# A change to a kernel

A Trainium2 kernel in raw Bass. Each change is traced through the code before it is run; then its result is given, and at the end why.

## The inputs

From the reference program:

~~~python
kernel_name = 'mk_adj_ffn_d1_adj_512_3ea8b1'
~~~

The reference program's inputs, by name, type and shape:

~~~text
x: float32 [128, 64, 512]
adj: float32 [64, 64]
L0_gnn_w_qkv: float32 [512, 1536]
L0_gnn_w_proj: float32 [512, 512]
L0_gnn_b_proj: float32 [512]
L0_gnn_ln_gamma: float32 [512]
L0_gnn_ln_beta: float32 [512]
L0_ffn_gfc1_w: float32 [512, 512]
L0_ffn_gfc1_b: float32 [512]
L0_ffn_gfc2_w: float32 [8, 512]
L0_ffn_gfc2_b: float32 [8]
L0_ffn_W1: float32 [2048, 512]
L0_ffn_b1: float32 [2048]
L0_ffn_W2: float32 [512, 2048]
L0_ffn_b2: float32 [512]
L0_ffn_ln_g: float32 [512]
L0_ffn_ln_b: float32 [512]
L0_ffn_tv_W1: float32 [8, 2048, 512]
L0_ffn_tv_b1: float32 [8, 2048]
L0_ffn_tv_W2: float32 [8, 512, 2048]
L0_ffn_tv_b2: float32 [8, 512]
L0_ffn_tv_ln_g: float32 [8, 512]
L0_ffn_tv_ln_b: float32 [8, 512]
~~~

## The kernel

This version passes the check below. Parts that the changes do not touch are left out, as marked.

~~~python
from contextlib import ExitStack
import concourse.bass as bass
import numpy as np
from concourse import mybir
P = 128
GRAPHS, NODES, D = 128, 64, 512
F, E, H = 2048, 8, 8
HD = D // H
TOK = GRAPHS * NODES
KD = D // P
EPS = 1e-5
LN_MERGE = 0.03
# ... lines 13 to 19 left out
MAT = F * D
HROW = MAT // 2
GB = 32
GROUPS = GRAPHS // GB
GT = GB * NODES
PR = GT // P
# ... lines 26 to 47 left out
class Step:
    def __init__(self, j, par):
        self.j, self.par = j, par
        self.n = 2 * j + par
    def __add__(self, k):
        q = self.par + k
        return Step(self.j + q // 2, q % 2)
    def exists(self):
        return not isinstance(self.n, int) or self.n >= 0
ST = 256
NST = TOK // ST
TI = ST // P
CUT_E = E * MAT // NST // P
CUT_B = MAT // NST // P
CUT = CUT_E + CUT_B
def attend(nc, t, keep):
    gate_sum = keep["gate_sum"]
    ident = keep["ident"]
    with ExitStack() as ctx:
# ... lines 67 to 70 left out
        wqkv = sb("wqkv", [P, KD, 3 * D])
        wproj = sb("wproj", [P, KD, D])
        gfc1 = sb("gfc1", [P, KD, D])
        gfc1_b = sb("gfc1_b", [P, KD])
        bproj = sb("bproj", [P, D])
        gamma = sb("gamma", [P, D])
        beta = sb("beta", [P, D])
        adj = sb("adj", [P, NODES])
        mask = sb("mask", [P, NODES])
        power = sb("power", [P, TI])
        x_in = sb("x_in", [P, 2, TI, D])
        x_res = sb("x_res", [P, TI, D])
        n1 = sb("n1", [P, TI, D])
        n1T = sb("n1T", [P, KD, ST])
        qkT = sb("qkT", [P, 2, 2 * KD, ST])
        v = sb("v", [P, 2, TI, D])
# ... lines 87 to 90 left out
        probs = sb("probs", [P, TI, 2, H // 2, P])
        probsT = sb("probsT", [P, TI, H, P])
        oT = sb("oT", [P, TI, KD, P])
        o2 = sb("o2", [P, TI, D])
        ln = sb("ln", [P, TI, D])
        x1 = sb("x1", [P, TI, D])
        n2 = sb("n2", [P, TI, D])
# ... lines 98 to 102 left out
        st_x, ag_x, rs_x = sb("st_x", [P, TI, 6]), sb("ag_x", [P, TI, 2]), sb("rs_x", [P, TI])
        ve_x = sb("ve_x", [P, TI])
        st_y, ag_y, rs_y = sb("st_y", [P, 2 * TI, 6]), sb("ag_y", [P, 2 * TI, 2]), sb("rs_y", [P, 2 * TI])
        ve_y = sb("ve_y", [P, 2 * TI])
# ... lines 107 to 110 left out
        rest_added = sem("rest_added")
        x_loaded = [sem("x_loaded0"), sem("x_loaded1")]
        res_loaded = sem("res_loaded")
        x_filled, y_filled, z_filled = sem("x_filled"), sem("y_filled"), sem("z_filled")
        x_emptied = sem("x_emptied")
        y_emptied_act, y_emptied_dve = sem("y_emptied_act"), sem("y_emptied_dve")
# ... lines 117 to 120 left out
        var_y, rstd_y = sem("var_y"), sem("rstd_y")
        x1_ready, n2_ready = sem("x1_ready"), sem("n2_ready")
# ... lines 123 to 136 left out
        XU, YU, ZU = 8, 10, 4
        Y_ORDER = ["S0", "S1", "P0a", "P0b", "O0", "P1a", "P1b", "R0", "O1", "R1"]
        Y_DVE = [u[0] in "SR" for u in Y_ORDER]
        NDVE = sum(Y_DVE)
        def yi(name):
            return Y_ORDER.index(name)
        def y_free(pe, s, k, needed=None):
            if needed is not None:
# ... lines 145 to 147 left out
                pe.wait_ge(y_emptied_act, s.n * (YU - NDVE) + rank)
# ... lines 149 to 152 left out
            if not ps.exists():
                return
            rank = sum(1 for i in range(prev + 1) if Y_DVE[i] == Y_DVE[prev])
            if Y_DVE[prev]:
                wait_apart(pe, y_emptied_dve, ps.n * NDVE + rank, consts_in, 16 * NCONST)
            else:
                wait_apart(pe, y_emptied_act, ps.n * (YU - NDVE) + rank, consts_in, 16 * NCONST)
        def bank_y(k):
            return ps_y[:, k % 2, :]
        def act_rank(name):
            return sum(1 for i in range(yi(name) + 1) if not Y_DVE[i])
        def dve_rank(name):
            return sum(1 for i in range(yi(name) + 1) if Y_DVE[i])
        xt = t["x"].rearrange("(s i p) d -> s p i d", i=TI, p=P)
        x1t = t["x1"].rearrange("(s i p) d -> s p i d", i=TI, p=P)
        n2t = t["n2"].rearrange("(s i p) d -> s p i d", i=TI, p=P)
        n2Tt = t["n2T"].rearrange("k p (s c) -> s p k c", c=ST)
        def tile_of(dram, s):
# ... lines 171 to 179 stand in the diff
            body(Step(NST // 2 - 1, 1), False, False)
            after()
        NCONST = 9
        with nc.Block() as block:
            @block.sync
            def _(sp):
                def load_x(s):
                    q = s + (-2)
                    if q.exists():
                        sp.wait_ge(n1_ready, q.n + 1)
                    sp.dma_start(x_in[:, s.par], tile_of(xt, s)).then_inc(x_loaded[s.par], 16)
                def load_whole(s, m):
                    for src, at, n in ((t[f"tvW{m + 1}"], 0, CUT_E), (t[f"W{m + 1}"], CUT_E, CUT_B)):
                        src = src.rearrange("(s p c) -> s p c", p=P, c=n)
                        sp.dma_start(whole[:, m, at:at + n], src[bass.ds(s.n, 1)].rearrange("s p c -> (s p) c")
                                     ).then_inc(whole_in[m], 16)
                def store_parts(s, m):
                    wait_apart(sp, low_cut[m], s.n + 1, zero_set, 1)
                    for c in range(PAIRS):
                        sp.dma_start(rows_e[m][bass.ds(c * E * BLOCKS_E + s.n, 1)].rearrange("a h p c -> (a h) p c"),
                                     part[T_PART[c]][:, m, 0:CUT_E]).then_inc(parts_stored[m], 16)
                    for k in range(3):
                        sp.dma_start(rows_b[m][bass.ds((BASE_ROW + k) * BLOCKS_B + s.n, 1)
                                               ].rearrange("a h p c -> (a h) p c"),
                                     part[k][:, m, CUT_E:CUT]).then_inc(parts_stored[m], 16)
                def store_n2T(s):
                    sp.wait_ge(z_emptied, ZU * s.n + 2)
# ... lines 207 to 216 stand in the diff
                    for dst, src in ((wqkv, "wqkv"), (gfc1, "gfc1T"), (wproj, "wproj")):
                        sp.dma_start(dst[:], t[src].rearrange("(k p) n -> p k n", p=P)).then_inc(consts_in, 16)
                    sp.dma_start(gfc1_b[:], t["gfc1_b"]).then_inc(consts_in, 16)
                    for dst, src in ((bproj, "bproj"), (gamma, "gamma"), (beta, "beta")):
                        sp.dma_start(dst[:], t[src].partition_broadcast(P)).then_inc(consts_in, 16)
                    for h in range(2):
                        sp.dma_start(adj[64 * h:64 * h + 64, :], t["adj"]).then_inc(consts_in, 16)
                    load_x(Step(0, 1))
                    for m in range(2):
                        load_whole(Step(0, 0), m)
                    sp.wait_ge(zero_set, 1)
                    for m in (1, 2):
                        for row in range(KROWS):
                            if row % HALF >= BASE_ROW + 3:
                                dst = t[f"s{m}"][row * HROW:(row + 1) * HROW].rearrange("(p a c) -> p a c", p=P, c=512)
                                sp.dma_start(dst, zero[:].unsqueeze(1).broadcast_to([P, dst.shape[1], 512])
                                             ).then_inc(zero_stored, 16)
# ... lines 234 to 242 stand in the diff
                    q = s + (-1)
                    if q.exists():
                        store_x1(q)
# ... lines 246 to 251 stand in the diff
                def after():
                    end = Step(NST // 2 - 1, 1)
                    store_n2T(end + (-1))
                    store_x1(end)
                    store_n2(end)
                    store_n2T(end)
                    sp.wait_ge(n2T_stored, 16 * NST)
                    sp.wait_ge(x1_stored, 16 * NST)
                    sp.wait_ge(n2_stored, 16 * NST)
                    sp.wait_ge(zero_stored, 16 * 2 * 2 * (HALF - BASE_ROW - 3))
                    for m in range(2):
                        sp.wait_ge(parts_stored[m], STORES * NST)
                run(sp, body, before, after)
            @block.tensor
            def _(pe):
                def x_fill(s, k):
# ... lines 268 to 270 left out
                    elif q.exists():
# ... lines 272 to 284 left out
                    else:
                        i = k - 6
                        for c in range(KD):
                            last = pe.matmul(bank[:], n1T[:, c, i * P:(i + 1) * P], wqkv[:, c, 2 * D:3 * D],
                                             start=(c == 0), stop=(c == KD - 1))
                    last.then_inc(x_filled, 1)
                def y_fill(s, name):
                    k, i = yi(name), int(name[1])
                    y_free(pe, s, k, {"O": f"P{i}b", "R": f"O{i}"}.get(name[0]))
                    bank = bank_y(k)
                    if name[0] == "S":
# ... lines 296 to 298 left out
                        for at in range(0, ST, NODES):
                            g = at // NODES
                            out_rows = slice(NODES * (g % 2), NODES * (g % 2) + NODES)
# ... lines 302 to 319 left out
                    else:
                        for c in range(KD):
                            last = pe.matmul(bank[:], oT[:, i, c, :], wproj[:, c, :],
                                             start=(c == 0), stop=(c == KD - 1))
                    last.then_inc(y_filled, 1)
                def z_fill(s, k):
                    if not s.exists():
                        return
                    q, prev = (s, k - 2) if k >= 2 else (s + (-1), k + 2)
                    if k == 2:
                        pe.wait_ge(z_emptied, ZU * s.n + 2)
                    elif q.exists():
# ... lines 332 to 338 stand in the diff
                        for m in range(2):
                            ch = 2 * (k - 2) + m
                            for c in range(KD):
                                last = pe.matmul(bank[:, m * ST:(m + 1) * ST], gfc1[:, c, ch * P:(ch + 1) * P],
                                                 n2T[:, c, :], start=(c == 0), stop=(c == KD - 1))
                    last.then_inc(z_filled, 1)
                def before():
                    pe.wait_ge(consts_in, 16 * NCONST)
# ... lines 347 to 381 stand in the diff
                def x_empty(s, k):
                    act.wait_ge(x_filled, XU * s.n + k + 1)
                    bank = ps_x[:, k % 4, :]
                    if k < 2:
                        dst = n1T[:, :, k * P:(k + 1) * P]
                        src = bank.rearrange("p (c n) -> p c n", n=P)
                    elif k < 6:
                        dst = qkT[:, s.par, 2 * (k - 2):2 * (k - 2) + 2, :]
                        src = bank.rearrange("p (c n) -> p c n", n=ST)
                    else:
                        dst, src = v[:, s.par, k - 6, :], bank
                    nc.scalar.activation(dst, src, ACT.Copy).then_inc(x_emptied, 1)
                def y_empty(s, name):
                    k, i = yi(name), int(name[1])
                    act.wait_ge(y_filled, YU * s.n + k + 1)
                    src = bank_y(k).rearrange("p (c n) -> p c n", n=P)
                    if name[0] == "P":
                        h = (H // 2) * (name[2] == "b")
                        dst = probsT[:, i, h:h + 4, :]
                    else:
                        dst = oT[:, i]
                    nc.scalar.activation(dst, src, ACT.Copy).then_inc(y_emptied_act, 1)
                def exponent(s, i):
                    act.wait_ge(shifted, TI * s.n + i + 1)
                    nc.scalar.activation(scores[:, i], scores[:, i], ACT.Exp).then_inc(exp_done, 1)
                def z_empty(s, k):
                    if not s.exists():
                        return
                    q = s + (-1)
                    act.wait_ge(z_filled, ZU * s.n + k + 1)
                    bank = ps_z[:, k % 2, :]
                    if k < 2:
                        if k == 0 and q.exists():
                            act.wait_ge(n2T_stored, 16 * (q.n + 1))
                        nc.scalar.activation(n2T[:, :, k * P:(k + 1) * P], bank.rearrange("p (c n) -> p c n", n=P),
                                             ACT.Copy).then_inc(z_emptied, 1)
                        return
                    if q.exists():
                        act.wait_ge(gate_summed, 2 * q.n + k - 1)
                    for m in range(2):
                        ch = 2 * (k - 2) + m
                        last = nc.scalar.activation(gate_h[:, k - 2, m, :], bank[:, m * ST:(m + 1) * ST], ACT.Relu,
                                                    bias=gfc1_b[:, ch:ch + 1])
                    last.then_inc(z_emptied, 1)
                def cut_high(s, m):
                    act.wait_ge(whole_in[m], 32 * (s.n + 1))
                    q = s + (-1)
                    if q.exists():
                        act.wait_ge(parts_stored[m], STORES * (q.n + 1))
                    nc.scalar.activation(part[0][:, m, :], whole[:, m, :], ACT.Copy).then_inc(high_cut[m], 1)
                def cut_mid(s, m):
                    act.wait_ge(high_off[m], s.n + 1)
                    nc.scalar.activation(part[1][:, m, :], whole[:, m, :], ACT.Copy).then_inc(mid_cut[m], 1)
                def before():
                    act.wait_ge(consts_in, 16 * NCONST)
# ... lines 437 to 477 stand in the diff
                        count[0] += 1
                        ins.then_inc(dve_link, 1)
                        if by_stats:
                            wait_apart(dve, dve_link, base + count[0], consts_in, 16 * NCONST)
                        else:
                            dve.wait_ge(dve_link, base + count[0])
                    return link, count
                def normalise(s, base):
                    link, count = linker(base)
                    q = s + (-1)
                    dve.wait_ge(x_loaded[s.par], 16 * (s.j + 1))
                    for i in range(TI):
                        last = nc.vector.bn_stats(st_x[:, i, :], x_in[:, s.par, i, :])
                    link(last, True)
                    for i in range(TI):
                        last = nc.vector.bn_aggr(ag_x[:, i, :], st_x[:, i, :])
                    link(last)
                    if q.exists():
                        dve.wait_ge(rstd_x, q.n + 1)
                    nc.vector.tensor_scalar(ve_x[:], ag_x[:, :, 1], EPS, None, ALU.add).then_inc(var_x, 1)
                    dve.wait_ge(rstd_x, s.n + 1)
                    if q.exists():
                        dve.wait_ge(x_filled, XU * q.n + 2)
                    for i in range(TI):
                        last = nc.vector.tensor_scalar(n1[:, i, :], x_in[:, s.par, i, :], ag_x[:, i, 0:1],
                                                       rs_x[:, i:i + 1], ALU.subtract, ALU.mult)
                    last.then_inc(n1_ready, 1)
                    assert count[0] == L_LINKS
                def softmax_shift(s, i, link):
                    q = s + (-1)
                    dve.wait_ge(y_filled, YU * s.n + yi(f"S{i}") + 1)
                    if q.exists():
                        dve.wait_ge(probs_ready, 2 * q.n + i + 1)
                    nc.vector.scalar_tensor_tensor(
                        out=scores[:, i], in0=bank_y(yi(f"S{i}")).rearrange("p (h m) -> p h m", h=H),
                        scalar=float(HD) ** -0.5, in1=mask[:].unsqueeze(1).broadcast_to([P, H, NODES]),
                        op0=ALU.mult, op1=ALU.add).then_inc(y_emptied_dve, 1)
                    dve.wait_ge(y_emptied_dve, NDVE * s.n + dve_rank(f"S{i}"))
                    link(nc.vector.tensor_reduce(top[:, i, :], scores[:, i], AX.X, ALU.max))
                    nc.vector.tensor_tensor(scores[:, i], scores[:, i],
                                            top[:, i, :].unsqueeze(2).broadcast_to([P, H, NODES]),
                                            ALU.subtract).then_inc(shifted, 1)
                def softmax_total(s, i, link):
                    dve.wait_ge(exp_done, TI * s.n + i + 1)
                    link(nc.vector.tensor_reduce(total[:, i, :], scores[:, i], AX.X, ALU.add))
                    nc.vector.reciprocal(inv[:, i, :], total[:, i, :]).then_inc(inv_ready, 1)
                def gate_total(s, k):
                    if not s.exists():
                        return
                    dve.wait_ge(z_emptied, ZU * s.n + k + 1)
                    nc.vector.tensor_reduce(
# ... lines 529 to 564 stand in the diff
                                            ALU.subtract).then_inc(high_off[m], 1)
                def cut_low(s, m):
                    dve.wait_ge(mid_cut[m], s.n + 1)
                    nc.vector.tensor_tensor(part[2][:, m, :], whole[:, m, :], part[1][:, m, :],
                                            ALU.subtract).then_inc(low_cut[m], 1)
                def before():
                    nc.vector.memset(zero[:], 0.0).then_inc(zero_set, 1)
                    nc.vector.memset(power[:], -0.5).then_inc(consts_set, 1)
                    nc.vector.memset(probs[:], 0.0).then_inc(consts_set, 1)
                    dve.wait_ge(consts_in, 16 * NCONST)
                    nc.vector.tensor_scalar(mask[:], adj[:], 0.0, NEG, ALU.is_equal, ALU.mult).then_inc(consts_set, 1)
                    dve.wait_ge(consts_set, 3)
                    normalise(Step(0, 0), 0)
# ... lines 578 to 615 stand in the diff
                run(dve, body, before, after)
            @block.gpsimd
            def _(pool):
                def power_x(s):
                    pool.wait_ge(var_x, s.n + 1)
                    if (s + (-1)).exists():
                        pool.wait_ge(n1_ready, s.n)
                    nc.gpsimd.tensor_tensor(rs_x[:], ve_x[:], power[:], ALU.pow).then_inc(rstd_x, 1)
                def scale(s, i):
                    q = s + (-1)
                    pool.wait_ge(inv_ready, TI * s.n + i + 1)
                    if q.exists():
                        pool.wait_ge(y_filled, YU * q.n + yi("P1" + "ab"[i]) + 1)
                    for g in range(2):
                        r = slice(g * NODES, (g + 1) * NODES)
                        for tile in range(TI):
                            hs = slice(tile * (H // 2), (tile + 1) * (H // 2))
                            last = nc.gpsimd.tensor_tensor(
# ... lines 634 to 668 stand in the diff
            return ctx.enter_context(nc.sbuf_tensor(name, shape, dt))
        def sem(name):
            return ctx.enter_context(nc.semaphore(name))
        fc2 = sb("fc2", [P, KD, P])
        fc2_b = sb("fc2_b", [P, 1])
        sel = sb("sel", [P, 8])
        sel9 = sb("sel9", [E + 1, 2])
        g = sb("g", [P, GRAPHS])
        rest = sb("g_rest", [P, GRAPHS])
        part = [sb(f"g_part{k}", [P, GRAPHS], BF16) for k in range(3)]
        mix = sb("g_mix", [P, 2, GRAPHS])
        tvb1 = sb("tvb1", [E + 1, F])
        lnp = sb("lnp", [E, 2, D])
        lnq = sb("lnq", [E, 2, D])
        lnr = sb("lnr", [P, 2, D])
# ... lines 684 to 688 left out
        with nc.Block() as block:
            @block.sync
            def _(sp):
                def load(dst, src):
                    sp.dma_start(dst, src).then_inc(loaded, 16)
                    nload[0] += 1
                sp.wait_ge(cleared, 3)
# ... lines 696 to 703 left out
                load(tvb1[E:E + 1, :], t["b1"].unsqueeze(0))
                load(keep["tvb2"][0:E, :], t["tvb2"])
                load(keep["tvb2"][E:E + 1, :], t["b2"].unsqueeze(0))
# ... lines 707 to 712 left out
            def _(dve):
# ... lines 714 to 717 left out
                count = [0]
                def link(ins):
                    count[0] += 1
                    ins.then_inc(cut, 1)
                    dve.wait_ge(cut, count[0])
                link(nc.vector.tensor_tensor(lnp[:], lnp[:], lnq[:], ALU.subtract))
                dve.wait_ge(filled, 1)
                link(nc.vector.tensor_scalar(g[:], ps[:, 0, 0:GRAPHS], 1.0 / NODES, fc2_b[:, 0:1],
                                             ALU.mult, ALU.add))
                link(nc.vector.tensor_scalar(g9[:], g[0:E + 1, :], sel9[:, 0:1], sel9[:, 1:2],
                                             ALU.mult, ALU.add))
                link(nc.vector.tensor_copy(part[0][:], g[:]))
                link(nc.vector.tensor_tensor(rest[:], g[:], part[0][:], ALU.subtract))
                link(nc.vector.tensor_copy(part[1][:], rest[:]))
                link(nc.vector.tensor_tensor(part[2][:], rest[:], part[1][:], ALU.subtract))
                for half in range(2):
                    one = sel[:, 4 * half + 3:4 * half + 4]
                    link(nc.vector.tensor_scalar(mix[:, 0, :], part[0][:], sel[:, 4 * half:4 * half + 1], one,
                                                 ALU.mult, ALU.add))
                    link(nc.vector.scalar_tensor_tensor(out=mix[:, 1, :], in0=part[1][:],
                                                        scalar=sel[:, 4 * half + 1:4 * half + 2],
                                                        in1=mix[:, 0, :], op0=ALU.mult, op1=ALU.add))
                    link(nc.vector.scalar_tensor_tensor(
                        out=gblk[:, :, half, :], in0=part[2][:].rearrange("p (g b) -> p g b", b=GB),
                        scalar=sel[:, 4 * half + 2:4 * half + 3],
                        in1=mix[:, 1, :].rearrange("p (g b) -> p g b", b=GB), op0=ALU.mult, op1=ALU.add))
                for m in range(2):
                    dve.wait_ge(filled, 2 + m)
                    link(nc.vector.scalar_tensor_tensor(out=lnw[:, m, :], in0=ps[:, 1 + m, :], scalar=LN_MERGE,
                                                        in1=lnr[:, m, :], op0=ALU.mult, op1=ALU.add))
# ... lines 748 to 768 left out
def feed(nc, t, keep):
    gblk, g9, b1m, lnw, ident = keep["gblk"], keep["g9"], keep["b1m"], keep["lnw"], keep["ident"]
    tvb2 = keep["tvb2"]
    with ExitStack() as ctx:
# ... lines 773 to 779 left out
        acc = sb("acc", [P, PR, D])
# ... lines 781 to 786 left out
        x_row = sb("x_row", [P, 2, 2, D])
        st, ag = sb("st_f", [P, PR, 6]), sb("ag_f", [P, PR, 2])
        ve, rs, shift = sb("ve_f", [P, PR]), sb("rs_f", [P, PR]), sb("shift_f", [P, PR])
        power = sb("power_f", [P, PR])
# ... lines 791 to 799 left out
        power_set = sem("power_set")
# ... lines 801 to 821 left out
        def all_groups(engine, group):
            group(0, True, False)
            with engine.Fori(1, GROUPS - 1) as g:
# ... lines 825 to 829 left out
        n2t = t["n2"].rearrange("(a i p) d -> a p i d", i=4, p=P)
        x1t = t["x1"].rearrange("(a i p) d -> a p i d", i=2, p=P)
        yt = t["y"].rearrange("(a i p) d -> a p i d", i=2, p=P)
        with nc.Block() as block:
            @block.sync
            def _(sp):
                def unit(u, src, at):
                    for k in range(4):
                        sp.wait_ge(merged, 8 * u + 2 * k + 2)
                        sp.dma_start(pieces[:, k, :], src[bass.ds(at + k, 1)].rearrange("a p c -> (a p) c")
                                     ).then_inc(piece_in[k], 16)
                with sp.Fori(0, GROUPS) as g:
                    with sp.Fori(0, FT) as f:
# ... lines 843 to 848 left out
            def _(pe):
                def merge(u, second, q):
# ... lines 851 to 853 left out
                    for r in range(16):
                        if second:
                            at = ((q % 2) * 16 + r) * P
                        else:
                            at = (r % 8) * D + ((q % 2) * 2 + r // 8) * P
# ... lines 859 to 868 left out
                def free_first(g, f, k):
                    before = dve_base(g, f) - (INIT if isinstance(f, int) and f == 0 else 0)
                    pe.wait_ge(work_dve, before - 4 + k + 1)
# ... lines 872 to 950 left out
                def group(g, first, last):
                    wait_apart(pe, nT_loaded, 16 * (g + 1), power_set, 1)
                    tile(g, 0, 1)
                    with pe.Fori(1, FT - 1) as f:
# ... lines 955 to 961 left out
            def keep(eng, copy, u, second, s, q, done):
                eng.wait_ge(merged, 8 + 8 * u + q + 1)
                bank = ps_m[:, q % 2, :]
                if second:
                    src = bank.rearrange("p (r h b) -> p b h r", r=16, h=2)
                    dst = slot[:, s, :].rearrange("p (b h r) -> p b h r", b=GB, h=2)[:, :, :, 16 * q:16 * q + 16]
                    last = copy(dst, src)
                else:
                    for m in range(2):
                        c = 2 * (q % 2) + m
                        src = bank[:, 512 * m:512 * (m + 1)].rearrange("p (r h b) -> p b h r", r=8, h=2)
                        dst = slot[:, s, :].rearrange("p (k b h r) -> p k b h r", k=KD, b=GB, h=2)[
                            :, c, :, :, 8 * (q // 2):8 * (q // 2) + 8]
                        last = copy(dst, src)
                last.then_inc(done, 1)
            @block.scalar
            def _(act):
                def copy(dst, src):
                    return nc.scalar.activation(dst, src, ACT.Copy)
# ... lines 981 to 1001 left out
                def gates_of(g, is_first):
                    if not is_first:
                        act.wait_ge(merged, 8 + 8 * UNITS * g)
                    nc.scalar.activation(gnow[:].rearrange("p (h b) -> p h b", b=GB).unsqueeze(1),
                                         gblk[0:KROWS, bass.ds(g, 1)], ACT.Copy).then_inc(g_ready, 1)
                def tile(g, f, following, unfinished=False):
                    u = g * UNITS + f * 4
                    nc.scalar.activation(bnow[:].unsqueeze(1), b1m[:, bass.ds(f, 1), bass.ds(g * GB, GB)],
# ... lines 1010 to 1042 left out
                def group(g, first, last):
                    tile(g, 0, 1, not first)
                    with act.Fori(1, FT - 1) as f:
# ... lines 1046 to 1056 left out
            def _(dve):
                LINKS = 2 + PR
                def copy(dst, src):
                    return nc.vector.tensor_copy(dst, src)
                def keep_dve(u, second, s, q):
                    keep(dve, copy, u, second, s, q, kept_dve)
                def add_second(g, f, cd, q):
# ... lines 1064 to 1068 left out
                    nc.vector.tensor_tensor(part, ps_w[:, k % 4, :].rearrange("p (i d) -> p i d", d=256),
                                            part, ALU.add).then_inc(work_dve, 1)
                def second_bias(g):
                    def spread(i):
                        if i >= 2:
                            dve.wait_ge(work, init_index(g, i - 2))
                        for h in range(2):
                            last = nc.vector.tensor_copy(
                                gtok[:, i % 2, h * NODES:(h + 1) * NODES],
                                g9[:, bass.ds(g * GB + 2 * i + h, 1)].broadcast_to([E + 1, NODES]))
# ... lines 1079 to 1081 left out
                    for i in range(INIT):
                        dve.wait_ge(acc_in[i // 4], 16 * (g + 1))
                        dve.wait_ge(work, init_index(g, i))
                        nc.vector.tensor_tensor(acc[:, i, :], ps_w[:, i % 4, :], acc[:, i, :],
                                                ALU.add).then_inc(work_dve, 1)
                        if i + 2 < INIT:
                            spread(i + 2)
                def link(ins, g, k, by_stats=False):
                    ins.then_inc(link_f, 1)
                    if by_stats:
                        wait_apart(dve, link_f, g * LINKS + k, power_set, 1)
                    else:
                        dve.wait_ge(link_f, g * LINKS + k)
                def stats(g):
                    dve.wait_ge(work_dve, CREDIT + (g + 1) * DVE_G)
                    for i in range(PR):
                        ins = nc.vector.bn_stats(st[:, i, :], acc[:, i, :])
                    link(ins, g, 1, True)
                    for i in range(PR):
                        ins = nc.vector.bn_aggr(ag[:, i, :], st[:, i, :])
                    link(ins, g, 2)
                    nc.vector.tensor_scalar(ve[:], ag[:, :, 1], EPS, None, ALU.add).then_inc(var_f, 1)
                    dve.wait_ge(rstd_f, g + 1)
                    nc.vector.scalar_tensor_tensor(out=shift[:], in0=ag[:, :, 0], scalar=-1.0, in1=rs[:],
                                                   op0=ALU.mult, op1=ALU.mult).then_inc(shift_ready, 1)
                def scale_rows(g, rows):
                    for i in rows:
                        dve.wait_ge(normed, g * PR + i + 1)
                        link(nc.vector.tensor_tensor(acc[:, i, :], acc[:, i, :], lnw[:, 0, :], ALU.mult),
                             g, 3 + i)
                        nc.vector.tensor_tensor(acc[:, i, :], acc[:, i, :], lnw[:, 1, :], ALU.add).then_inc(scaled, 1)
# ... lines 1113 to 1134 left out
                def group(g, first, last):
                    tile(g, 0, 1, not first)
                    with dve.Fori(1, FT - 1) as f:
# ... lines 1138 to 1142 left out
                nc.vector.memset(power[:], -0.5).then_inc(power_set, 1)
# ... lines 1144 to 1149 left out
            def _(pool):
# ... lines 1151 to 1160 left out
                def group(g, first, last):
# ... lines 1162 to 1169 left out
                    nc.gpsimd.tensor_tensor(rs[:], ve[:], power[:], ALU.pow).then_inc(rstd_f, 1)
                    for i in range(PAIR):
# ... lines 1172 to 1174 left out
                        nc.gpsimd.tensor_tensor(x_row[:, b], acc[:, 2 * i:2 * i + 2, :], x_row[:, b],
                                                ALU.add).then_inc(y_ready, 1)
# ... lines 1177 to 1191 left out
def graph_ffn(nc, t):
    with ExitStack() as ctx:
        def sb(name, shape, dt=F32):
            return ctx.enter_context(nc.sbuf_tensor(name, shape, dt))
        keep = {
# ... lines 1197 to 1201 left out
            "lnw": sb("lnw", [P, 2, D]),
            "tvb2": sb("tvb2", [E + 1, D]),
        }
        ident_in = ctx.enter_context(nc.semaphore("ident_in"))
        with nc.Block() as block:
            @block.sync
            def _(sp):
                sp.dma_start(keep["ident"][:], t["ident"]).then_inc(ident_in, 16)
                sp.wait_ge(ident_in, 16)
# ... lines 1211 to 1213 left out
def kernel(**inputs):
# ... lines 1215 to 1217 left out
    def rows_of(w, matrix):
        n = w.shape[0]
        if matrix == 1:
            return w.reshape(n, F // 64, 2, 32, D).transpose(0, 2, 1, 3, 4).reshape(n, 2, HROW)
        return w.reshape(n, 2, 2, P, FT, P).transpose(0, 2, 1, 4, 3, 5).reshape(n, 2, HROW)
    def shares(w, matrix, count):
        r = rows_of(w, matrix)
        return r.reshape(r.shape[0], 2, count, -1).transpose(0, 2, 1, 3).reshape(-1)
# ... lines 1226 to 1228 left out
    arrays = {
        "x": i["x"].reshape(TOK, D),
# ... lines 1231 to 1234 left out
        "gamma": i["L0_gnn_ln_gamma"],
        "beta": i["L0_gnn_ln_beta"],
# ... lines 1237 to 1240 left out
        "W1": shares(i["L0_ffn_W1"][None], 1, NST),
        "b1": i["L0_ffn_b1"],
        "W2": shares(i["L0_ffn_W2"][None], 2, NST),
# ... lines 1244 to 1246 left out
        "tvW1": shares(i["L0_ffn_tv_W1"], 1, NST // E),
        "tvb1": i["L0_ffn_tv_b1"],
        "tvW2": shares(i["L0_ffn_tv_W2"], 2, NST // E),
# ... lines 1250 to 1261 left out
    t["y"] = nc.dram_tensor("out_y", (TOK, D), F32, kind="ExternalOutput").ap()
    for name, shape, dt in (("x1", (TOK, D), F32), ("n2", (TOK, D), F32), ("n2T", (KD, P, TOK), F32),
# ... lines 1264 to 1267 left out
    return r.results[0]["out_y"].reshape(GRAPHS, NODES, D)
~~~

## The check

Each version is built for the chip and then run in the instruction-level simulator with its race detector on. The run must end, and the outputs must be finite and agree with the reference within bounds. A version can fail by a data race, a semaphore race, a deadlock, NaN or inf, wrong values, a read of memory that it has not written, or a refusal by the build. The simulator fills memory that was never written with NaN and refuses most reads of bytes that still belong to an earlier tile.

## Change 1, to the kernel above

~~~diff
--- before.py
+++ after.py
@@ -171,9 +171,9 @@
             return dram[bass.ds(s.n, 1)].rearrange("s p i d -> (s p) i d")
         def run(engine, body, before, after):
             before()
-            body(Step(0, 0), True, True)
-            body(Step(0, 1), True, True)
-            with engine.Fori(1, NST // 2 - 1) as j:
+            for n in range(4):
+                body(Step(n // 2, n % 2), True, True)
+            with engine.Fori(2, NST // 2 - 1) as j:
                 body(Step(j, 0), True, True)
                 body(Step(j, 1), True, True)
             body(Step(NST // 2 - 1, 0), True, False)
@@ -207,10 +207,10 @@
                     sp.dma_start(n2Tt[bass.ds(s.n, 1)].rearrange("s p k c -> (s p) k c"),
                                  n2T[:]).then_inc(n2T_stored, 16)
                 def store_x1(s):
-                    sp.wait_ge(x1_ready, TI * (s.n + 1))
+                    sp.wait_ge(x1_ready, s.n + 1)
                     sp.dma_start(tile_of(x1t, s), x1[:]).then_inc(x1_stored, 16)
                 def store_n2(s):
-                    sp.wait_ge(n2_ready, TI * (s.n + 1))
+                    sp.wait_ge(n2_ready, s.n + 1)
                     sp.dma_start(tile_of(n2t, s), n2[:]).then_inc(n2_stored, 16)
                 def before():
                     load_x(Step(0, 0))
@@ -234,9 +234,6 @@
                 def body(s, has_x, has_l):
                     if has_l:
                         load_x(s + 2)
-                    r = s + (-2)
-                    if r.exists():
-                        store_n2T(r)
                     store_parts(s, 0)
                     if has_x:
                         load_whole(s + 1, 0)
@@ -246,6 +243,9 @@
                     sp.dma_start(x_res[:], tile_of(xt, s)).then_inc(res_loaded, 16)
                     if q.exists():
                         store_n2(q)
+                    z = s + (-2)
+                    if z.exists():
+                        store_n2T(z)
                     store_parts(s, 1)
                     if has_x:
                         load_whole(s + 1, 1)
@@ -332,7 +332,8 @@
                         pe.wait_ge(z_emptied, ZU * q.n + prev + 1)
                     bank = ps_z[:, k % 2, :]
                     if k < 2:
-                        pe.wait_ge(n2_ready, TI * s.n + k + 1)
+                        if k == 0:
+                            pe.wait_ge(n2_ready, s.n + 1)
                         for c in range(KD):
                             last = pe.transpose(bank[:, c * P:(c + 1) * P], n2[:, k, c * P:(c + 1) * P], ident[:])
                     else:
@@ -347,35 +348,36 @@
                     for k in range(XU):
                         x_fill(Step(0, 0), k)
                 def body(s, has_x, has_l):
-                    z = s + (-1)
+                    z = s + (-2)
                     def x(k):
                         if has_x:
                             x_fill(s + 1, k)
                     y_fill(s, "S0")
                     y_fill(s, "S1")
+                    z_fill(z, 0)
+                    z_fill(z, 1)
                     x(0)
                     x(1)
                     x(2)
                     x(3)
                     y_fill(s, "P0a")
                     y_fill(s, "P0b")
+                    z_fill(z, 2)
                     y_fill(s, "O0")
-                    x(4)
                     y_fill(s, "P1a")
                     y_fill(s, "P1b")
+                    x(4)
                     y_fill(s, "R0")
+                    z_fill(z, 3)
                     y_fill(s, "O1")
                     x(5)
+                    x(6)
+                    x(7)
                     y_fill(s, "R1")
-                    z_fill(z, 0)
-                    z_fill(z, 1)
-                    x(6)
-                    z_fill(z, 2)
-                    x(7)
-                    z_fill(z, 3)
                 def after():
-                    for k in range(ZU):
-                        z_fill(Step(NST // 2 - 1, 1), k)
+                    for s in (Step(NST // 2 - 1, 0), Step(NST // 2 - 1, 1)):
+                        for k in range(ZU):
+                            z_fill(s, k)
                 run(pe, body, before, after)
             @block.scalar
             def _(act):
@@ -437,41 +439,42 @@
                     for k in range(XU):
                         x_empty(Step(0, 0), k)
                 def body(s, has_x, has_l):
-                    z = s + (-1)
+                    z = s + (-2)
                     def x(k):
                         if has_x:
                             x_empty(s + 1, k)
+                    exponent(s, 0)
+                    z_empty(z, 0)
+                    exponent(s, 1)
+                    z_empty(z, 1)
                     x(0)
                     x(1)
                     cut_high(s, 0)
-                    exponent(s, 0)
-                    exponent(s, 1)
                     x(2)
                     x(3)
-                    cut_mid(s, 0)
                     y_empty(s, "P0a")
                     y_empty(s, "P0b")
+                    z_empty(z, 2)
                     y_empty(s, "O0")
-                    cut_high(s, 1)
-                    x(4)
+                    cut_mid(s, 0)
                     y_empty(s, "P1a")
                     y_empty(s, "P1b")
+                    x(4)
+                    cut_high(s, 1)
+                    z_empty(z, 3)
                     y_empty(s, "O1")
                     x(5)
+                    x(6)
                     cut_mid(s, 1)
-                    z_empty(z, 0)
-                    z_empty(z, 1)
-                    x(6)
-                    z_empty(z, 2)
                     x(7)
-                    z_empty(z, 3)
                 def after():
-                    for k in range(ZU):
-                        z_empty(Step(NST // 2 - 1, 1), k)
+                    for s in (Step(NST // 2 - 1, 0), Step(NST // 2 - 1, 1)):
+                        for k in range(ZU):
+                            z_empty(s, k)
                 run(act, body, before, after)
             @block.vector
             def _(dve):
-                L_LINKS, Y_LINKS, W_LINKS = 2, TI * 2, TI * 6
+                L_LINKS, Y_LINKS, W_LINKS = 2, TI * 2, 6
                 def linker(base):
                     count = [0]
                     def link(ins, by_stats=False):
@@ -529,36 +532,45 @@
                         gate_sum[:, 2 * (k - 2):2 * (k - 2) + 2, bass.ds(4 * s.n, 4)],
                         gate_h[:, k - 2].rearrange("p m (b n) -> p m b n", n=NODES), AX.X,
                         ALU.add).then_inc(gate_summed, 1)
-                def norm(s, i, which, src, link):
-                    c = 2 * i + which
+                def statistics(s, which, src, link):
+                    c = slice(TI * which, TI * which + TI)
                     q = s + (-1)
-                    link(nc.vector.bn_stats(st_y[:, c, :], src), True)
-                    link(nc.vector.bn_aggr(ag_y[:, c, :], st_y[:, c, :]))
+                    for i in range(TI):
+                        last = nc.vector.bn_stats(st_y[:, TI * which + i, :], src[:, i, :])
+                    link(last, True)
+                    for i in range(TI):
+                        last = nc.vector.bn_aggr(ag_y[:, TI * which + i, :], st_y[:, TI * which + i, :])
+                    link(last)
                     if q.exists():
-                        dve.wait_ge(rstd_y, 4 * q.n + c + 1)
-                    nc.vector.tensor_scalar(ve_y[:, c:c + 1], ag_y[:, c, 1:2], EPS, None, ALU.add).then_inc(var_y, 1)
-                    dve.wait_ge(rstd_y, 4 * s.n + c + 1)
-                    return ag_y[:, c, 0:1], rs_y[:, c:c + 1]
+                        dve.wait_ge(rstd_y, 2 * q.n + which + 1)
+                    nc.vector.tensor_scalar(ve_y[:, c], ag_y[:, c, 1], EPS, None, ALU.add).then_inc(var_y, 1)
+                def norm(s, which, dst, src):
+                    dve.wait_ge(rstd_y, 2 * s.n + which + 1)
+                    for i in range(TI):
+                        c = TI * which + i
+                        last = nc.vector.tensor_scalar(dst[:, i, :], src[:, i, :], ag_y[:, c, 0:1],
+                                                       rs_y[:, c:c + 1], ALU.subtract, ALU.mult)
+                    return last
                 def empty_projection(s, i):
                     dve.wait_ge(y_filled, YU * s.n + yi(f"R{i}") + 1)
                     nc.vector.tensor_tensor(o2[:, i, :], bank_y(yi(f"R{i}")), bproj[:],
                                             ALU.add).then_inc(y_emptied_dve, 1)
-                def finish(s, i, link):
+                def residual(s, link):
                     q = s + (-1)
-                    dve.wait_ge(y_emptied_dve, NDVE * s.n + dve_rank(f"R{i}"))
-                    mean, rstd = norm(s, i, 0, o2[:, i, :], link)
-                    link(nc.vector.tensor_scalar(ln[:, i, :], o2[:, i, :], mean, rstd, ALU.subtract, ALU.mult))
-                    link(nc.vector.tensor_tensor(ln[:, i, :], ln[:, i, :], gamma[:], ALU.mult))
+                    link(norm(s, 0, ln, o2))
+                    link(nc.vector.tensor_tensor(ln[:], ln[:], gamma[:].unsqueeze(1).broadcast_to([P, TI, D]),
+                                                 ALU.mult))
                     if q.exists():
                         dve.wait_ge(x1_stored, 16 * (q.n + 1))
+                    dve.wait_ge(rest_added, 2 * s.n + 2)
+                    nc.vector.tensor_tensor(x1[:], x_res[:], ln[:], ALU.add).then_inc(x1_ready, 1)
+                    dve.wait_ge(x1_ready, s.n + 1)
+                def next_norm(s):
+                    q = s + (-1)
+                    if q.exists():
                         dve.wait_ge(n2_stored, 16 * (q.n + 1))
                         dve.wait_ge(z_filled, ZU * q.n + 2)
-                    dve.wait_ge(rest_added, 2 * TI * s.n + 2 * i + 2)
-                    nc.vector.tensor_tensor(x1[:, i, :], x_res[:, i, :], ln[:, i, :], ALU.add).then_inc(x1_ready, 1)
-                    dve.wait_ge(x1_ready, TI * s.n + i + 1)
-                    mean, rstd = norm(s, i, 1, x1[:, i, :], link)
-                    nc.vector.tensor_scalar(n2[:, i, :], x1[:, i, :], mean, rstd, ALU.subtract,
-                                            ALU.mult).then_inc(n2_ready, 1)
+                    norm(s, 1, n2, x1).then_inc(n2_ready, 1)
                 def take_high(s, m):
                     dve.wait_ge(high_cut[m], s.n + 1)
                     nc.vector.tensor_tensor(whole[:, m, :], whole[:, m, :], part[0][:, m, :],
@@ -578,38 +590,44 @@
                     normalise(Step(0, 1), L_LINKS)
                 def body(s, has_x, has_l):
                     base = (L_LINKS + Y_LINKS + W_LINKS) * s.n + 2 * L_LINKS
-                    z, y = s + (-1), s + (-2)
-                    if z.exists():
+                    w, z = s + (-1), s + (-2)
+                    if w.exists():
                         base -= W_LINKS
                     if not has_x:
                         base -= L_LINKS
                     link, count = linker(base)
                     for i in range(TI):
                         softmax_shift(s, i, link)
-                    take_high(s, 0)
+                    if w.exists():
+                        statistics(w, 0, o2, link)
                     for i in range(TI):
                         softmax_total(s, i, link)
-                    gate_total(y, 2)
-                    gate_total(y, 3)
-                    if z.exists():
-                        finish(z, 0, link)
+                    take_high(s, 0)
+                    if w.exists():
+                        residual(w, link)
+                        statistics(w, 1, x1, link)
                     cut_low(s, 0)
+                    if w.exists():
+                        next_norm(w)
+                    gate_total(z, 2)
+                    take_high(s, 1)
                     empty_projection(s, 0)
-                    take_high(s, 1)
-                    if z.exists():
-                        finish(z, 1, link)
-                    empty_projection(s, 1)
-                    cut_low(s, 1)
-                    assert count[0] == Y_LINKS + (W_LINKS if z.exists() else 0)
+                    assert count[0] == Y_LINKS + (W_LINKS if w.exists() else 0)
                     if has_l:
                         normalise(s + 2, base + count[0])
+                    gate_total(z, 3)
+                    cut_low(s, 1)
+                    empty_projection(s, 1)
                 def after():
                     end = Step(NST // 2 - 1, 1)
                     link, _ = linker((L_LINKS + Y_LINKS + W_LINKS) * NST - W_LINKS)
                     gate_total(end + (-1), 2)
                     gate_total(end + (-1), 3)
-                    for i in range(TI):
-                        finish(end, i, link)
+                    dve.wait_ge(y_emptied_dve, NDVE * (end.n + 1))
+                    statistics(end, 0, o2, link)
+                    residual(end, link)
+                    statistics(end, 1, x1, link)
+                    next_norm(end)
                     gate_total(end, 2)
                     gate_total(end, 3)
                     dve.wait_ge(gate_summed, 2 * NST)
@@ -634,35 +652,40 @@
                                 probs[r, tile, i, :, g * NODES:(g + 1) * NODES], scores[r, i, hs],
                                 inv[r, i, hs].unsqueeze(2).broadcast_to([NODES, H // 2, NODES]), ALU.mult)
                     last.then_inc(probs_ready, 1)
-                def power_y(s, c):
-                    pool.wait_ge(var_y, 4 * s.n + c + 1)
-                    nc.gpsimd.tensor_tensor(rs_y[:, c:c + 1], ve_y[:, c:c + 1], power[:, 0:1],
-                                            ALU.pow).then_inc(rstd_y, 1)
-                def add_rest(s, i):
-                    if i == 0:
-                        pool.wait_ge(res_loaded, 16 * (s.n + 1))
-                    nc.gpsimd.tensor_tensor(x_res[:, i, :], x_res[:, i, :], beta[:], ALU.add).then_inc(rest_added, 1)
-                    pool.wait_ge(rest_added, 2 * TI * s.n + 2 * i + 1)
-                    pool.wait_ge(y_emptied_dve, NDVE * s.n + dve_rank(f"R{i}"))
-                    nc.gpsimd.tensor_tensor(x_res[:, i, :], x_res[:, i, :], o2[:, i, :], ALU.add).then_inc(rest_added, 1)
+                def power_y(s, which):
+                    c = slice(TI * which, TI * which + TI)
+                    pool.wait_ge(var_y, 2 * s.n + which + 1)
+                    nc.gpsimd.tensor_tensor(rs_y[:, c], ve_y[:, c], power[:], ALU.pow).then_inc(rstd_y, 1)
+                def add_rest(s):
+                    pool.wait_ge(res_loaded, 16 * (s.n + 1))
+                    nc.gpsimd.tensor_tensor(x_res[:], x_res[:], beta[:].unsqueeze(1).broadcast_to([P, TI, D]),
+                                            ALU.add).then_inc(rest_added, 1)
+                    pool.wait_ge(rest_added, 2 * s.n + 1)
+                    pool.wait_ge(y_emptied_dve, NDVE * (s.n + 1))
+                    nc.gpsimd.tensor_tensor(x_res[:], x_res[:], o2[:], ALU.add).then_inc(rest_added, 1)
                 def before():
                     pool.wait_ge(consts_set, 3)
                     power_x(Step(0, 0))
                     power_x(Step(0, 1))
-                def finish(s):
-                    for i in range(TI):
-                        power_y(s, 2 * i)
-                        add_rest(s, i)
-                        power_y(s, 2 * i + 1)
                 def body(s, has_x, has_l):
+                    w = s + (-1)
+                    if w.exists():
+                        add_rest(w)
+                        power_y(w, 0)
+                        pool.wait_ge(rstd_y, 2 * w.n + 1)
                     scale(s, 0)
                     scale(s, 1)
                     pool.wait_ge(probs_ready, 2 * s.n + 2)
-                    if (s + (-1)).exists():
-                        finish(s + (-1))
+                    if w.exists():
+                        power_y(w, 1)
                     if has_l:
                         power_x(s + 2)
-                run(pool, body, before, lambda: finish(Step(NST // 2 - 1, 1)))
+                def after():
+                    end = Step(NST // 2 - 1, 1)
+                    add_rest(end)
+                    power_y(end, 0)
+                    power_y(end, 1)
+                run(pool, body, before, after)
 def gates(nc, t, keep):
     with ExitStack() as ctx:
         def sb(name, shape, dt=F32):
~~~

### Trace

1. Hunks in order.
- `run`: four peeled bodies, then `Fori(2, NST // 2 - 1)`.
- SP: thresholds on `x1_ready` and `n2_ready` drop the TI factor. `store_n2T(s-2)` moves behind `store_n2(s-1)`.
- PE: `z_fill` waits for `n2_ready` at k=0 only. z becomes s-2, with its fills spread over the body; x(4), x(6), x(7) move.
- ACT: z becomes s-2. The exponents come first, the cuts move, and `after` drains two steps.
- DVE: `W_LINKS` = 6. `finish` splits into `statistics`, `residual` and `next_norm` over both tiles; the body is reordered.
- Pool: `power_y` works on 2 columns, `add_rest` on both tiles; order changes. Buffers: st_y, ag_y, ve_y, rs_y, o2, ln, x1, n2, x_res.

2. Trips. NST = 8192/256 = 32. Peeled n=0..3, loop j=2..14 gives n=4..29, then n=30 and n=31. `Step(0,0)+(-2)` has n=-2 and does not exist. At j=2, s-2 is n=2, a real step. All 32 are covered once.

3. Are the `dve_link` targets still exact? `before` gives 4. Body 0 adds 4 (softmax) and 2 (normalise), giving 10. Body 1 base = 12·1+4-6 = 10. It adds 4, then statistics 2, residual 2, statistics 2, then normalise 2, reaching 22; body 2 base = 24+4-6 = 22. Body 30 base = 358 with no normalise, reaching 368; body 31 base = 372+4-6-2 = 368, reaching 378; `after` uses 12·32-6 = 378. The assert compares 4+6 = 10 before normalise. Exact.

4. The removed wait on `y_emptied_dve` before reading o2. `statistics(w, 0, o2)` now has none of its own. Just before it `softmax_shift(s,1)` waits `NDVE*s.n + 2`, which exceeds 4·(w.n+1); both projections of w have completed. `after` has its own wait for 4·32. Pool waits `NDVE*(s.n+1)`.

5. Who may overwrite o2? `empty_projection(s,0)` writes it later in the body. Pool's read ends in `rest_added` 2w+2, awaited in `residual`; the DVE reads end in `link(norm(...))`. Ordered.

6. ve_y, ag_y, rs_y. `ag_y[:, c, 1]` with c = 0:2 or 2:4 is [P,2], matching `ve_y[:, c]` and `power[:]` [P,2], all written by memset or a preceding op. bn_stats to bn_aggr and bn_aggr to ve_y are each linked. The link sits on the second tile's instruction; VectorE is strict FIFO in the Trainium skill's tensor engine page, and the first tile's instruction precedes it. ve_y reuse waits `rstd_y` 2q+which+1. rs_y reuse: Pool waits `var_y`, incremented after DVE's earlier norm and its later links. Closed.

7. Could two Pool increments of `rstd_y` be unordered? The Trainium skill's GPSIMD page says consecutive Pool instructions are no barrier between cores. power_y(w,0) is followed by `pool.wait_ge(rstd_y, 2 * w.n + 1)`. power_y(w,1) to power_y(w+1,0): the latter waits var_y 2w+3, sent after `next_norm(w)` waited rstd_y 2w+2. In `after`, var_y 2·31+2 comes after `residual` waited for rstd_y 63. Ordered. `rest_added`: the first add is awaited by 2s+1, the second by DVE before x1_ready, which gates the next x_res load.

8. x_res and x1. The load of x_res(s) follows `store_x1(s-1)`, which waits x1_ready = s, incremented by the single DVE add that reads x_res. RAW on x1 is closed by `dve.wait_ge(x1_ready, s.n + 1)`, which both the bn_stats and the norm follow. ln is linked before the multiply and again before the add.

9. n2, with z lagging two steps. `next_norm(s-1)` overwrites n2(s-2), so it waits z_filled 4(s-2)+2 and n2_stored for s-2. PE fills z0, z1 of s-2 right after S1 of s, needing n2_ready = s-1 from DVE body s-1. Middle trip s=10: DVE waits z_filled 34; PE body 10 fills z=8 early (counts 33, 34), needing n2_ready 9 from DVE body 9. No cycle. For k=1 the missing n2_ready wait is covered by k=0 on the same queue, as one increment now covers both tiles.

10. n2T and gate_h. z_empty(8,0) waits n2T_stored 16·8, from store_n2T(7) in SP body 9. Prior PE reads of n2T for z=7 precede fill (8,0), and MATMULs complete in order. gate_h: z_empty(8,2) waits gate_summed 15, z_empty(8,3) waits 16, both from DVE body 9. gate_total(8,2) waits z_emptied 35, from ACT body 10.

11. Deadlock over one body s. DVE shifts, statistics(w,0), totals; Pool has done add_rest(w) (x_res loaded in SP body s-1), power_y(w,0), then scales. DVE residual needs only those. PE proceeds to P0a, P0b, z2, O0. ACT reaches cut_mid(s,0), whose high_off comes from take_high before residual. cut_low(s,0) passes; next_norm needs power_y(w,1), after the scales. SP: store_parts(s,0), store_x1, x_res, store_n2, store_n2T, in the order DVE produces them.

12. Second half. take_high(s,1) needs ACT cut_high(s,1) behind x4, which PE issues after P1b. R0 is filled, DVE empties it, and normalise(s+2) needs x_filled 8(s+1)+2 (earlier) and load_x(s+2) at the head of SP body s. z3 on PE follows R0; ACT empties it before O1. cut_low(s,1) needs cut_mid after x6, which PE issues after O1 without R1. R1 waits for R0's emptying, already done. No engine waits on something behind its own wait.

13. PSUM banks. y: R1 (k=9) waits R0's emptying; S1 waits R1's of s-1; increments stay S0,S1,R0,R1. ACT stays P0a,P0b,O0,P1a,P1b,O1. x order stays 0..7 on both. z fill k waits for the previous emptying of k%2. The S and P operand waits are in lines left out; their indices are unchanged, and the x emptyings for s still all occur in body s-1.

14. Last trips. Bodies handle z up to 29. SP `after` stores n2T 30, x1 31, n2 31, n2T 31. PE and ACT drain 30 then 31: fill (31,0) needs n2_ready 32 from next_norm(31), which waits z_filled 122, from draining 30. z_empty(31,2) waits gate_summed 61, from gate_total(30,2), first in DVE `after`. Totals reach 64.

15. Operands: broadcast gamma and beta are [P,2,512] SBUF views like the existing mask broadcast; Pool touches no PSUM. `wait_apart` is unseen; the by-stats link still precedes bn_aggr as before.

16. Nothing fails. The riskiest access is the o2 read in `statistics(w, 0, ...)` without its own wait, closed by `dve.wait_ge(y_emptied_dve, NDVE * s.n + dve_rank(...))` in `softmax_shift`. The forecast is a pass, with small doubt over hidden waits.

Verdict before the run: it passes the check (chance of passing: 88 in 100).

### Result

The version passed the check.

## Why change 1 passed

A near version failed with a data race:

~~~text
RaceCondition: Serialization hazard (Pool instruction with Q7 core 4 reading SBUF partitions 64-79 then Pool instruction with Q7 core 0 reading SBUF partitions 64-79): the earlier instruction is Pool instruction #19 and engine Pool is only synchronized with Pool instructions through #17 when the current instruction issues; two Q7 cores both reading, or both writing, the same 16 SBUF partitions at the same time can corrupt data and hang the Pool engine (seen on trn2 hardware). Make the Pool engine wait for the earlier instruction's completion before it issues the current one.
Earlier instruction:
[cut]
~~~

From that version to this one:

~~~diff
--- before.py
+++ after.py
@@ -672,6 +672,6 @@
                     if w.exists():
                         add_rest(w)
-                    if w.exists():
                         power_y(w, 0)
+                        pool.wait_ge(rstd_y, 2 * w.n + 1)
                     scale(s, 0)
                     scale(s, 1)
~~~

The easiest place to break was Pool's new order: the full-width `add_rest(w)` and `power_y(w, 0)` now come before `scale(s, 0)`. `scale` also issues instructions on `r` = 64 to 127. Cores are counted from the operand's start partition, so core 0 there serves 64-79, which core 4 serves in a full-width instruction.

The wait on `inv_ready` does not order the two. DVE sends it in `softmax_total`, before `residual(w, link)` waits for `rstd_y`. The line that does is `pool.wait_ge(rstd_y, 2 * w.n + 1)`. It waits for `power_y(w, 0)`, and each core reaches that only after its share of both adds.

Apart from a merged `if`, the near version lacks only this wait. Its message names core 4, then core 0, both reading 64-79. Likely the earlier instruction is `power_y(w, 0)` or the second add; the cut text does not say. The rule on two cores reading the same partitions comes from the message. The GPSIMD page adds that consecutive Pool instructions are no barrier.

In the earlier kernel `finish` came after the `probs_ready` wait, and DVE had waited for the last Pool results before sending the next `inv_ready`. The new `power_y(w, 1)` still follows `probs_ready`.

The trace in hindsight. The forecast was right. Step 7 came nearest: it quoted the deciding wait, but used it only to order `rstd_y` increments and never compared the partitions of `power_y` and `scale`. Step 16 named the o2 read as riskiest; the near run shows the Pool core overlap instead.

Step 11 is false in "DVE residual needs only those": `residual` also waits for `x1_stored`, 16·(q.n+1), met by a store issued in the previous SP body. Its last sentence is also false in "in the order DVE produces them": DVE sends `x1_ready` in `residual(w, link)` before `low_cut` in `cut_low(s, 0)`, while SP waits for `low_cut` first. This is harmless, since `cut_low(s, 0)` does not depend on the x1 store of w. The counts recomputed in steps 2, 3, 9, 10 and 14 hold.

Step 13 rested partly on left-out lines (the S and P operand waits), and step 15 on the unseen `wait_apart`. The pass settles those doubts for the simulator only; a chip run is not run.

To carry over. When Pool instructions are reordered so that a full-width one precedes one starting at another partition, map each core from its start partition and find a wait that makes Pool see the earlier instruction complete, even where both only read.
